# A change to a kernel

A Trainium2 kernel in raw Bass. Each change is traced through the code before it is run; then its result is given, and at the end why.

## The inputs

From the reference program:

~~~python
kernel_name = 'mk_decoder_preln_d2_seqx_r4_f83c89'
~~~

The reference program's inputs, by name, type and shape:

~~~text
x: float32 [16, 256, 256]
ctx_1024: float32 [16, 77, 256]
L0_attn_Wq_w: float32 [256, 256]
L0_attn_Wq_b: float32 [256]
L0_attn_Wk_w: float32 [256, 256]
L0_attn_Wk_b: float32 [256]
L0_attn_Wv_w: float32 [256, 256]
L0_attn_Wv_b: float32 [256]
L0_attn_convq_w: float32 [256, 256, 3]
L0_attn_convq_b: float32 [256]
L0_attn_convk_w: float32 [256, 256, 3]
L0_attn_convk_b: float32 [256]
L0_attn_qproj_w: float32 [256, 512]
L0_attn_qproj_b: float32 [256]
L0_attn_kproj_w: float32 [256, 512]
L0_attn_kproj_b: float32 [256]
L0_attn_tau1_w: float32 [512, 1, 3]
L0_attn_tau1_b: float32 [512]
L0_attn_tau2_w: float32 [16, 512, 1]
L0_attn_tau2_b: float32 [16]
L0_attn_del1_w: float32 [512, 1, 3]
L0_attn_del1_b: float32 [512]
L0_attn_del2_w: float32 [16, 512, 1]
L0_attn_del2_b: float32 [16]
L0_attn_out_w: float32 [256, 256]
L0_attn_out_b: float32 [256]
L0_xattn_Wq: float32 [256, 256]
L0_xattn_bq: float32 [256]
L0_xattn_Wk: float32 [256, 256]
L0_xattn_bk: float32 [256]
L0_xattn_Wv: float32 [256, 256]
L0_xattn_bv: float32 [256]
L0_xattn_Wp: float32 [256, 256]
L0_xattn_bp: float32 [256]
L0_ffn_W_router: float32 [8, 256]
L0_ffn_b_router: float32 [8]
L0_ffn_experts_inter: float32 [8, 256, 1024]
L0_ffn_experts_out: float32 [8, 1024, 256]
L1_attn_Wq: float32 [256, 256]
L1_attn_Wk: float32 [256, 256]
L1_attn_Wv: float32 [256, 256]
L1_attn_Wo: float32 [256, 256]
L1_xattn_w_cq: float32 [256]
L1_xattn_b_cq: float32 []
L1_xattn_w_c: float32 [256]
L1_xattn_b_c: float32 []
L1_xattn_w_q: float32 [256]
L1_xattn_b_q: float32 []
L1_xattn_W_l: float32 [256, 1024]
L1_xattn_b_l: float32 [256]
L1_ffn_gate_query: float32 [16, 256]
L1_ffn_log_temp: float32 []
L1_ffn_w1: float32 [16, 256, 1024]
L1_ffn_b1: float32 [16, 1024]
L1_ffn_w2: float32 [16, 1024, 256]
L1_ffn_b2: float32 [16, 256]
~~~

## The kernel

This version passes the check below. Parts that the changes do not touch are left out, as marked.

~~~python
from contextlib import ExitStack
import numpy as np
import concourse.bass as bass
from concourse import mybir
F32 = mybir.dt.float32
F16 = mybir.dt.float16
U32 = mybir.dt.uint32
ALU = mybir.AluOpType
ACT = mybir.ActivationFunctionType
AX = mybir.AxisListType
P = 128
B, S, D = 16, 256, 256
NT = S // P
TILES = B * NT
# ... lines 15 to 17 left out
CTX = 77
TAPS = 3
# ... lines 20 to 38 left out
class Order:
# ... lines 40 to 49 left out
    def restart(self):
        self.wait()
        self.eng.sem_clear(self.sem)
        self.n = 0
# ... lines 54 to 62 left out
        self.before, self.now = before, now
        self.after = None if now is None else now + 1
    def count(self, each, done):
        return self.now * each if done == each else self.before * each + done
def in_pairs(eng, body, n=B // 2):
    with eng.Fori(0, n - 1) as i:
        body(i, eng.snap(i + 1), False)
    body(n - 1, n, True)
def stagger(eng, twins, front, half):
# ... lines 72 to 75 left out
    first, second, last = (Turn(n, n + 1) for n in (0, 1, B // 2 - 1))
    front(twins[0], first)
    both(first, second, None)
    with eng.Fori(1, B // 2 - 1) as i:
        this = Turn(i, eng.snap(i + 1))
        both(this, Turn(this.now, eng.snap(i + 2)), Turn(i - 1, i))
    both(last, None, Turn(last.before - 1, last.before))
    half(twins[1], last, None, None, last)
def value(eng, v):
    return v if isinstance(v, int) else eng.snap(v)
def split_product(pe, out, left, right, first, last):
    for n, (a, b) in enumerate(((0, 0), (0, 1), (1, 0))):
        mm = pe.matmul(out, left[a], right[b], start=first and n == 0, stop=last and n == 2)
# ... lines 89 to 91 left out
def const_table():
# ... lines 93 to 115 left out
    c["spare_row"] = np.concatenate([E0 * CAP0 + k * B * S + tok for k in range(2)], 1)
# ... lines 117 to 364 left out
def first_attention(nc, mem):
    with ExitStack() as ctx:
# ... lines 367 to 378 left out
        twins = []
# ... lines 380 to 410 left out
        with nc.Block() as block:
# ... lines 412 to 572 left out
            def _(act):
# ... lines 574 to 580 left out
                def first_tap(u, i):
                    act.wait_ge(u["x_pad_ready"], i.now)
                    act.wait_ge(u["td_parts_made"], i.before)
                    for c in range(8):
                        ins = act.activation(u.dw_v[:, c, :], u.xp[:, (c // 2) % 2, 0:S], ACT.Identity,
                                             bias=mem.cols[:, dwb + c:dwb + c + 1],
                                             scale=mem.cols[:, dwc + TAPS * c:dwc + TAPS * c + 1])
# ... lines 588 to 594 left out
                def exp_td(u, i):
                    act.wait_ge(u["td_logits"], i.now)
                    act.activation(u.td[:, :], u.td[:, :], ACT.Exp, scale=-1.0).then_inc(u["td_exp"], 1)
# ... lines 598 to 611 left out
                def exponentials(u, i, c):
                    other = i.before if u.p == 0 else i.now
                    for p in range(2):
# ... lines 615 to 619 left out
                        act.activation(probs[c % 4][:, p * 512:(p + 1) * 512], scores_bank(u, c, p), ACT.Exp
# ... lines 621 to 656 left out
            def _(pool):
# ... lines 658 to 664 left out
                with pool.Fori(0, B // 2) as i:
                    this = Turn(i, pool.snap(i + 1))
# ... lines 667 to 669 left out
            def _(dve):
# ... lines 671 to 768 left out
                def front(w, j):
# ... lines 770 to 781 left out
                    order.restart()
                def half(u, i, w, j, w_before):
                    for s in range(8):
                        maximum(u, i, s)
                        if w and s == 0:
                            low_x(w, j)
                        if w and 2 <= s < 6:
                            convolve(w, j, s - 2)
                    stack_maxima(u, i)
                    copy_again(u, i)
                    if w:
                        take_qk(w, j)
                    if w_before:
                        update(twins[1 - u.p], w_before)
                    if w:
                        take_td(w, j)
                        scale_queries(w, j)
                        take_v(w, j)
                    take_weighed(u, i, 0)
                    if w:
                        stack_keys(w, j)
                        stack_queries(w, j)
                    take_weighed(u, i, 1)
                    take_weighed(u, i, 2)
                    if not (isinstance(i.before, int) and i.before == B // 2 - 1):
                        norm(u, Turn(i.now, None))
                    take_weighed(u, i, 3)
                    dve.wait_ge(u["q_stack_ready"], i.now)
                    divide_by_sums(dve, u, i.now, order, u.ring_bank, u.rec, u.on)
                    if w:
                        copy_keys(w, j)
                    else:
                        update(u, i)
                    order.restart()
                stagger(dve, twins, front, half)
def divide_by_sums(dve, u, now, order, o_bank, rec, on, floor=None):
    for t in range(NT):
        o = o_bank[t].rearrange("p (h c) -> p h c", c=32)
        r = rec[:, t * H:(t + 1) * H]
        dve.wait_ge(u[f"o_made{t}"], now)
        if floor is None:
            order.step(dve.reciprocal(r, o[:, :, DH]))
        else:
            order.step(dve.tensor_scalar(r, o[:, :, DH], floor, None, ALU.max))
            order.wait()
            order.step(dve.reciprocal(r, r))
        order.wait()
        ins = dve.tensor_tensor(tiles(on[:, :])[:, t, :].rearrange("p (h d) -> p h d", d=DH), o[:, :, 0:DH],
                                r.unsqueeze(2).to_broadcast([P, H, DH]), ALU.mult)
    ins.then_inc(u["on_ready"], 1)
def cross_attention(nc, mem, dram):
    with ExitStack() as ctx:
        sig = Signals(nc, ctx)
        NX = P + 8
        w_q, w_kv, w_o = (tiles(mem.w(n), KT) for n in ("x_q", "x_kv", "x_out"))
        def heads(a):
            return a.rearrange("p (h d) -> p h d", d=DH)
        twins = []
        for p in range(2):
            def sb(name, cols, dt=F32):
                return ctx.enter_context(nc.sbuf_tensor(f"b_{name}{p}", [P, cols], dt))
            u = Twin(sig, p)
            u.bank = mem.banks[4 * p:4 * p + 4]
            u.xn, u.q = sb("xn", W2), sb("q", W2)
            u.xn_t, u.q_t, u.o_t, u.c_t = sb("xn_t", KT * S), sb("q_t", KT * S), sb("o_t", KT * S), sb("c_t", KT * CTX)
            u.k, u.v, u.kv = sb("k", D), sb("v", KT * NX), sb("kv", KT * NX)
            u.kpeak, u.qpeak, u.rec = sb("kpeak", H), sb("qpeak", NT * H), sb("rec", NT * H)
            u.o, u.tmp = sb("o", W2), sb("tmp", W2)
            u.c_v, u.v_v, u.kv_v, u.xt_v, u.qt_v, u.ot_v = (tiles(t[:, :], KT)
                                                            for t in (u.c_t, u.v, u.kv, u.xn_t, u.q_t, u.o_t))
            u.weigh_bank = (u.bank[3], u.bank[0])
            twins.append(u)
        with nc.Block() as block:
            @block.sync
            def _(sp):
                with sp.Fori(0, B // 2) as i:
                    for u in twins:
                        sp.wait_ge(u["kv_projected"], i)
                        sp.dma_start(u.c_t[:, :], dram["ctx_t"][bass.ds((i * 2 + u.p) * P, P), :]
                                     ).then_inc(u["ctx_loaded"], 16)
# ... lines 862 to 876 stand in the diff
                        transpose_entry(pe, mem, u.bank[1], u.xn[:, :]).then_inc(u["xn_transposed"], 1)
                    for u in twins:
                        pe.wait_ge(u["xn_t_ready"], now)
                        pe.wait_ge(u["x_updated"], i)
                        for t in range(NT):
                            for h in range(KT):
                                mm = pe.matmul(u.bank[2][:, t * D:(t + 1) * D], u.xt_v[:, h, t * P:(t + 1) * P],
                                               w_q[:, h, :], start=h == 0, stop=h == KT - 1)
                        mm.then_inc(u["q_projected"], 1)
                    for u in twins:
                        pe.wait_ge(u["k_ready"], now)
                        pe.wait_ge(u["v_ready"], now)
                        for h in range(KT):
                            mm = pe.matmul(u.bank[3][:, h * NX:(h + 1) * NX], u.k[0:CTX, h * P:(h + 1) * P],
                                           u.v_v[0:CTX, h, :], start=True, stop=True)
                        mm.then_inc(u["kv_made"], 1)
                    for u in twins:
                        pe.wait_ge(u["q_ready"], now)
                        transpose_entry(pe, mem, u.bank[0], u.q[:, :]).then_inc(u["q_transposed"], 1)
                    for u in twins:
                        pe.wait_ge(u["q_t_ready"], now)
                        pe.wait_ge(u["kv_ready"], now)
                        for t in range(NT):
                            for h in range(KT):
                                mm = pe.matmul(u.weigh_bank[t][:, h * NX:(h + 1) * NX], u.qt_v[:, h, t * P:(t + 1) * P],
                                               u.kv_v[:, h, :], start=True, stop=True)
                        mm.then_inc(u["weighed"], 1)
# ... lines 904 to 909 stand in the diff
                            for h in range(KT):
# ... lines 911 to 928 stand in the diff
                        act.wait_ge(u["q_transposed"], now)
                        act.activation(u.q_t[:, :], u.bank[0], ACT.Copy).then_inc(u["q_t_ready"], 1)
# ... lines 931 to 936 stand in the diff
                for u in twins:
                    dve.memset(u.v_v[:, :, P:NX], 1.0)
                def shift(u, x, peak, rows, name):
                    n = x.shape[1] // DH
                    order.wait()
                    order.step(dve.tensor_reduce(peak[0:rows, :], heads(x), AX.X, ALU.max))
                    order.wait()
                    dve.tensor_tensor(heads(x), heads(x), peak[0:rows, :].unsqueeze(2).to_broadcast([rows, n, DH]),
                                      ALU.subtract).then_inc(u[name + "_shifted"], 1)
                def scale(u, x, peak, rows, name, now):
                    n = x.shape[1] // DH
                    dve.wait_ge(u[name + "_exp"], now)
                    order.step(dve.tensor_reduce(peak[0:rows, :], heads(x), AX.X, ALU.add))
                    order.wait()
                    order.step(dve.reciprocal(peak[0:rows, :], peak[0:rows, :]))
                    order.wait()
                    dve.tensor_tensor(heads(x), heads(x), peak[0:rows, :].unsqueeze(2).to_broadcast([rows, n, DH]),
                                      ALU.mult).then_inc(u[name + "_ready"], 1)
                def norm(i):
# ... lines 956 to 964 stand in the diff
                        for h in range(KT):
                            ins = dve.tensor_tensor(u.v_v[0:CTX, h, 0:P], u.bank[0][0:CTX, D + h * P:D + (h + 1) * P],
# ... lines 967 to 972 stand in the diff
                        for t in range(NT):
                            ins = dve.tensor_tensor(u.q[:, t * D:(t + 1) * D], u.bank[2][:, t * D:(t + 1) * D],
# ... lines 975 to 982 stand in the diff
                        dve.wait_ge(u["kv_made"], now)
                        dve.wait_ge(u["weighed"], i)
                        for h in range(KT):
                            ins = dve.tensor_tensor(u.kv_v[:, h, :], u.bank[3][:, h * NX:(h + 1) * NX],
                                                    mem.const("head_block"), ALU.mult)
                        ins.then_inc(u["kv_ready"], 1)
                    if not last:
                        norm(now)
                    for u in twins:
                        dve.wait_ge(u["weighed"], now)
                        dve.wait_ge(u["o_transposed"], i)
                        for t in range(NT):
                            nd, r = tiles(u.weigh_bank[t][:, 0:KT * NX], KT), tiles(u.rec[:, t * H:(t + 1) * H], KT)
                            order.step(dve.reciprocal(r, nd[:, :, P:NX]))
                        order.wait()
                        for t in range(NT):
                            nd, r = tiles(u.weigh_bank[t][:, 0:KT * NX], KT), tiles(u.rec[:, t * H:(t + 1) * H], KT)
                            for h in range(KT):
                                ins = dve.tensor_tensor(heads(u.o[:, t * D + h * P:t * D + (h + 1) * P]),
                                                        heads(nd[:, h, 0:P]),
                                                        r[:, h, :].unsqueeze(2).to_broadcast([P, 8, DH]), ALU.mult)
                        order.step(ins)
# ... lines 1005 to 1015 stand in the diff
    with ExitStack() as ctx:
        def sb(name, cols, dt=F32, c=ctx):
            return c.enter_context(nc.sbuf_tensor("c_" + name, [P, cols], dt))
        idx = [sb(f"scatter{k}", TILES, U32) for k in range(2)]
        with ExitStack() as early:
            xnorm = sb("xnorm", TILES * D, c=early)
            logits = sb("logits", TILES * E0, c=early)
            router_logits(nc, mem, xnorm, logits)
            choose_experts(nc, mem, logits, idx, mem.slot, mem.choice_weight)
            scatter_rows(nc, mem, dram, xnorm, idx)
        expert_blocks(nc, mem, dram)
def router_logits(nc, mem, xnorm, logits):
    with ExitStack() as ctx:
        sig = Signals(nc, ctx)
        xn, xn_t = ([ctx.enter_context(nc.sbuf_tensor(f"c_{n}{p}", [P, W2], F32)) for p in range(2)]
                    for n in ("xn", "xn_t"))
        bank, w_r, xt_v = mem.banks, tiles(mem.w("router"), KT), [tiles(t[:, :], KT) for t in xn_t]
        NE = NT * E0
        with nc.Block() as block:
            @block.tensor
            def _(pe):
                with pe.Fori(0, B // 2) as i:
                    now = pe.snap(i + 1)
                    for p in range(2):
                        pe.wait_ge(sig[f"xn_ready{p}"], now)
                        pe.wait_ge(sig[f"xn_t_ready{p}"], i)
                        transpose_entry(pe, mem, bank[p], xn[p][:, :]).then_inc(sig[f"xn_transposed{p}"], 1)
                    for p in range(2):
                        pe.wait_ge(sig[f"xn_t_ready{p}"], now)
                        pe.wait_ge(sig[f"logits_ready{p}"], i)
                        for t in range(NT):
                            for h in range(KT):
                                mm = pe.matmul(bank[2 + p][:, t * E0:(t + 1) * E0], xt_v[p][:, h, t * P:(t + 1) * P],
                                               w_r[:, h, :], start=h == 0, stop=h == KT - 1)
                        mm.then_inc(sig[f"logits_made{p}"], 1)
            @block.scalar
            def _(act):
                with act.Fori(0, B // 2) as i:
                    now = act.snap(i + 1)
                    for p in range(2):
                        act.wait_ge(sig[f"xn_transposed{p}"], now)
                        act.wait_ge(sig[f"logits_made{p}"], i)
                        act.activation(xn_t[p][:, :], bank[p], ACT.Copy).then_inc(sig[f"xn_t_ready{p}"], 1)
            @block.gpsimd
            def _(pool):
                with pool.Fori(0, B // 2) as i:
                    now = pool.snap(i + 1)
                    for p in range(2):
                        pool.wait_ge(sig[f"xn_ready{p}"], now)
                        settle(pool, sig)
                        pool.tensor_copy(xnorm[:, bass.ds((i * 2 + p) * W2, W2)], xn[p][:, :]
                                         ).then_inc(sig[f"xn_kept{p}"], 1)
            @block.vector
            def _(dve):
                def norm(i):
                    for p in range(2):
                        dve.wait_ge(sig[f"xn_transposed{p}"], i)
                        dve.wait_ge(sig[f"xn_kept{p}"], i)
                        normalize(dve, mem, value(dve, i * 2 + p), xn[p][:, :]).then_inc(sig[f"xn_ready{p}"], 1)
                def pair(i, now, last):
                    if not last:
                        norm(now)
                    for p in range(2):
                        dve.wait_ge(sig[f"logits_made{p}"], now)
                        for t in range(NT):
                            ins = dve.tensor_tensor(logits[:, bass.ds((i * 2 + p) * NE + t * E0, E0)],
                                                    bank[2 + p][:, t * E0:(t + 1) * E0], mem.row("router"), ALU.add)
                        ins.then_inc(sig[f"logits_ready{p}"], 1)
                norm(0)
                in_pairs(dve, pair)
def choose_experts(nc, mem, logits, idx, gidx, wgt):
    with ExitStack() as ctx:
        sig = Signals(nc, ctx)
        NE = TILES * E0
        def sb(name, cols):
            return ctx.enter_context(nc.sbuf_tensor("c_" + name, [P, cols], F32))
        w, cand, rest = sb("w", NE), sb("cand", NE), sb("rest", NE)
        sel = [sb(f"sel{k}", NE) for k in range(2)]
        chosen, total, upto, pos, keep, prod = (sb(n, NE) for n in ("chosen", "total", "upto", "pos", "keep", "prod"))
        red = sb("red", TILES)
# ... lines 1096 to 1105 left out
        with nc.Block() as block:
            @block.scalar
            def _(act):
                act.wait_ge(sig["shifted"], 1)
                act.activation(w[:, :], w[:, :], ACT.Exp).then_inc(sig["exp_done"], 1)
# ... lines 1111 to 1180 left out
def each_expert(eng, count, step):
    with eng.Fori(0, count // 2 - 1) as i:
        for p in range(2):
            step(p, Turn(eng.snap(i * 2 + p), eng.snap(i * 2 + p + 1)), 2)
# ... lines 1185 to 1335 left out
def linear_attention(nc, mem, dram):
    with ExitStack() as ctx:
# ... lines 1338 to 1345 left out
        twins = []
# ... lines 1347 to 1373 left out
        with nc.Block() as block:
            @block.tensor
            def _(pe):
# ... lines 1377 to 1388 left out
                def project_v(u, i):
                    pe.wait_ge(u["x_updated"], i.before)
                    for t in range(NT):
                        for h in range(KT):
                            mm = pe.matmul(u.high[:, t * D:(t + 1) * D], u.xt_v[:, h, t * P:(t + 1) * P],
                                           w_qkv[:, h, QK:QK + D], start=h == 0, stop=h == KT - 1)
                    mm.then_inc(u["v_made"], 1)
                def first_tile(u, i):
                    pe.wait_ge(u["v_ready"], i.now)
                    pe.wait_ge(u["phi_ready"], i.now)
                    for h in range(KT):
                        mm = pe.matmul(u.high[:, h * 2 * P:(h + 1) * 2 * P], u.phi_v[:, 0, D + h * P:D + (h + 1) * P],
                                       u.v_v[:, 0, 8 * h:8 * h + 8, :], start=True, stop=True)
                    mm.then_inc(u["kv_made"], 1)
                    for h in range(KT):
                        mm = pe.transpose(u.low[:, h * P:(h + 1) * P], u.phi_v[:, 1, h * P:(h + 1) * P],
                                          mem.const("ident"))
                    mm.then_inc(u["q1_made"], 1)
                def turn_stacks(u, i):
                    pe.wait_ge(u["q_stack_ready"], i.now)
                    transpose_stack(pe, mem, u.ring_bank[0], u.q_stack, 0).then_inc(u["q_t_made0"], 1)
                    transpose_stack(pe, mem, u.ring_bank[1], u.q_stack, 1).then_inc(u["q_t_made1"], 1)
                    pe.wait_ge(u["k_stack_ready"], i.now)
                    pe.wait_ge(u["kv_ready"], i.now)
                    transpose_stack(pe, mem, u.high, u.k_stack, 0).then_inc(u["k_t_made0"], 1)
                    pe.wait_ge(u["q1_ready"], i.now)
                    transpose_stack(pe, mem, u.low, u.k_stack, 1).then_inc(u["k_t_made1"], 1)
                def multiply(u, i, s):
                    t, f = divmod(s, 2)
                    if s == 0:
                        for n in range(NT):
                            pe.wait_ge(u[f"q_t_ready{n}"], i.now)
                            pe.wait_ge(u[f"k_t_ready{n}"], i.now)
                    for p in range(2):
                        if s:
                            pe.wait_ge(u["masked"], i.count(8, 2 * s - 1 + p))
                        part = slice(STACK * p, STACK * (p + 1))
                        for c in range(4):
                            mm = pe.matmul(u.ring_bank[p][:, c * P:(c + 1) * P],
                                           u.kt_v[part, 4 * f + c, t * P:(t + 1) * P],
                                           u.qt_v[part, 4 * f + c, t * P:(t + 1) * P], start=True, stop=True)
                        mm.then_inc(u["multiplied"], 1)
                def weigh(u, i, s):
                    t, f = divmod(s, 2)
                    pe.wait_ge(u["masked"], i.count(8, 2 * s + 2))
                    for g in (2 * f, 2 * f + 1):
                        out = u.o_bank[t][:, g * P:(g + 1) * P]
                        if t == 1:
                            pe.matmul(out, u.kv_v[:, f, (g % 2) * P:(g % 2 + 1) * P], u.q1_v[:, f, :], start=True,
                                      stop=False, skip_group_check=True)
                        for r in range(4):
                            hd = 4 * g + r
                            c, p = (hd % 8) // 2, hd % 2
                            mm = pe.matmul(out[32 * r:32 * r + 32, :], u.v_v[:, t, hd, :],
                                           prods[s][:, (p * 4 + c) * P:(p * 4 + c + 1) * P], start=t == 0, stop=True,
                                           tile_position=(0, 32 * r), skip_group_check=True)
                    mm.then_inc(u["weighed"], 1)
                def turn_weighed(u, i):
                    pe.wait_ge(u["masked"], i.count(8, 8))
                    for t in range(NT):
                        pe.wait_ge(u[f"o_t_ready{t}"], i.now)
                        for g in range(4):
                            mm = pe.transpose(u.ring_bank[t][:, g * P:(g + 1) * P], u.o_t_v[:, t, g, :],
                                              mem.const("ident"))
                        mm.then_inc(u[f"o_made{t}"], 1)
                def turn_o(u, i):
                    pe.wait_ge(u["on_ready"], i.now)
                    transpose_entry(pe, mem, u.low, u.on[:, :]).then_inc(u["on_transposed"], 1)
                def output(u, i):
                    pe.wait_ge(u["on_t_copied"], i.now)
                    for t in range(NT):
                        for h in range(KT):
                            mm = pe.matmul(u.high[:, t * D:(t + 1) * D], u.ont_v[:, h, t * P:(t + 1) * P],
                                           w_o[:, h, :], start=h == 0, stop=h == KT - 1)
                    mm.then_inc(u["out_made"], 1)
                def front(w, j):
                    turn_x(w, j)
                    for t in range(NT):
                        project_qk(w, j, t)
                    project_v(w, j)
# ... lines 1469 to 1477 stand in the diff
                    multiply(u, i, 2)
                    weigh(u, i, 0)
                    if w:
                        project_qk(w, j, 1)
                    multiply(u, i, 3)
                    weigh(u, i, 1)
                    if w:
                        project_v(w, j)
                    weigh(u, i, 2)
                    weigh(u, i, 3)
                    turn_weighed(u, i)
                    turn_o(u, i)
                    if w:
                        first_tile(w, j)
                    output(u, i)
                    if w:
                        turn_stacks(w, j)
                stagger(pe, twins, front, half)
            @block.scalar
            def _(act):
                act.preload_act_table(ACT.Exp)
                def deviation(u, i):
                    act.wait_ge(u["var_ready"], i.now)
                    act.activation(u.std, u.var, ACT.Sqrt).then_inc(u["std_ready"], 1)
                def copy_x(u, i):
                    act.wait_ge(u["xn_transposed"], i.now)
                    act.wait_ge(u["v_made"], i.before)
                    act.activation(u.xn_t[:, :], u.low, ACT.Copy).then_inc(u["xn_t_ready"], 1)
                def copy_v(u, i):
                    act.wait_ge(u["v_made"], i.now)
                    act.wait_ge(u["weighed"], i.count(4, 0))
                    act.activation(u.v_v[:, :, :, 0:DH], u.high.rearrange("p (t h d) -> p t h d", t=NT, d=DH),
                                   ACT.Copy).then_inc(u["v_ready"], 1)
                def exp_neg(u, i):
                    act.wait_ge(u["neg_ready"], i.now)
                    act.activation(u.neg[:, :], u.neg[:, :], ACT.Exp).then_inc(u["neg_exp"], 1)
                def high_queries(u, i):
                    act.wait_ge(u["phi_ready"], i.now)
                    act.wait_ge(u["k_t_made1"], i.before)
                    for t in range(NT):
                        ins = act.activation(u.qst[:, t, :, 0:2 * DH].rearrange("p a (r d) -> p a r d", r=2),
                                             heads(u.phi_v[:, t, 0:D]).unsqueeze(2).to_broadcast([P, H, 2, DH]), ACT.Copy)
                    ins.then_inc(u["q_hi"], 1)
                def copy_queries(u, i):
                    for t in range(NT):
                        act.wait_ge(u[f"q_t_made{t}"], i.now)
                        act.activation(u.qt_v[:, :, t * P:(t + 1) * P], fp16_bank(u.ring_bank[t]), ACT.Copy
                                       ).then_inc(u[f"q_t_ready{t}"], 1)
                def copy_weighed(u, i, t):
                    act.wait_ge(u["weighed"], i.count(4, 2 * t + 2))
                    act.activation(u.o_t_v[:, t, :, :], u.o_bank[t].rearrange("p (g n) -> p g n", g=4), ACT.Copy
                                   ).then_inc(u[f"o_t_ready{t}"], 1)
                def copy_o(u, i):
                    act.wait_ge(u["on_transposed"], i.now)
                    act.activation(u.on_t[:, :], u.low, ACT.Copy).then_inc(u["on_t_copied"], 1)
                def front(w, j):
                    deviation(w, j)
                    deviation(twins[1], j)
                    copy_x(w, j)
                    copy_v(w, j)
                    exp_neg(w, j)
                    high_queries(w, j)
                    copy_queries(w, j)
                def half(u, i, w, j, w_before):
                    if w:
                        copy_x(w, j)
                    copy_weighed(u, i, 0)
                    if w:
                        copy_v(w, j)
                    copy_weighed(u, i, 1)
                    if w:
                        exp_neg(w, j)
                    copy_o(u, i)
                    if w:
                        high_queries(w, j)
                    if not (isinstance(i.before, int) and i.before == B // 2 - 1):
                        deviation(u, Turn(i.now, i.after))
                    if w:
                        copy_queries(w, j)
                stagger(act, twins, front, half)
            @block.gpsimd
            def _(pool):
# ... lines 1560 to 1583 left out
                for b in range(B):
                    high_keys(b)
                    if b + 2 < B:
                        gather(b + 2)
            @block.vector
            def _(dve):
# ... lines 1590 to 1678 left out
                def front(w, j):
# ... lines 1680 to 1691 left out
                    order.restart()
                def half(u, i, w, j, w_before):
# ... lines 1694 to 1703 left out
                    more = not (isinstance(i.before, int) and i.before == B // 2 - 1)
# ... lines 1705 to 1718 left out
                    order.restart()
                stagger(dve, twins, front, half)
def coattention(nc, mem, dram):
    with ExitStack() as ctx:
# ... lines 1723 to 1727 left out
        twins = []
        for p in range(2):
# ... lines 1730 to 1733 left out
            u.xn, u.xn_t, u.c_t, u.c_n = sb("xn", W2), sb("xn_t", KT * S), sb("c_t", KT * CTX), sb("c_n", D)
            u.sim_w = sb("sim_w", KT * CTX)
            u.a, u.a_t = sb("a", NT * CTX), sb("a_t", S)
# ... lines 1737 to 1745 left out
            u.a_turned = u.bank[3][0:CTX, 0:S]
            u.similar, u.b_out, u.q2c_out = (u.bank[1][:, a:z] for a, z in ((0, 256), (256, 256 + NT), (264, 264 + KT)))
            twins.append(u)
        with nc.Block() as block:
            @block.sync
            def _(sp):
                with sp.Fori(0, B // 2) as i:
                    for u in twins:
# ... lines 1754 to 1757 left out
                        sp.dma_start(u.c_n[0:CTX, :], dram["ctx"][bass.ds(b * CTX, CTX), :]
                                     ).then_inc(u["ctx_loaded"], 16)
            @block.tensor
            def _(pe):
                pe.wait_ge(sig["w_q_ready"], 1)
                with pe.Fori(0, B // 2) as i:
                    now = pe.snap(i + 1)
# ... lines 1765 to 1768 left out
                    for u in twins:
# ... lines 1770 to 1772 left out
                        for t in range(NT):
                            out = u.similar[:, t * CTX:(t + 1) * CTX]
# ... lines 1775 to 1796 left out
                    for u in twins:
                        pe.wait_ge(u["a_t_ready"], now)
                        pe.wait_ge(u["ctx_loaded"], pe.snap(now * 16))
                        pe.wait_ge(u["c2q_ready"], i)
                        for h in range(KT):
                            mm = pe.matmul(u.bank[2][:, h * S:(h + 1) * S], u.c_n[0:CTX, h * P:(h + 1) * P],
                                           u.a_t[0:CTX, :], start=True, stop=True)
# ... lines 1804 to 1826 left out
            def _(act):
                act.preload_act_table(ACT.Exp)
                with act.Fori(0, B // 2) as i:
                    now = act.snap(i + 1)
# ... lines 1831 to 1834 left out
                    for u in twins:
                        act.wait_ge(u["neg_peak_ready"], now)
                        for t in range(NT):
                            ins = act.activation(u.a_v[:, t, :], u.a_v[:, t, :], ACT.Exp, bias=u.neg_peak[:, t:t + 1])
                        ins.then_inc(u["a_exp"], 1)
                    for u in twins:
                        act.wait_ge(u["top_ready"], now)
                        act.wait_ge(u["b_col_made"], i)
                        act.activation(u.e_row[0:1, :], u.peak_row, ACT.Exp, bias=u.top[0:1, :]
# ... lines 1844 to 1849 left out
            def _(dve):
# ... lines 1851 to 1857 left out
                def front(i):
                    for u in twins:
                        dve.wait_ge(u["q2c_made"], i)
                        normalize(dve, mem, value(dve, i * 2 + u.p), u.xn[:, :]).then_inc(u["xn_ready"], 1)
                        dve.wait_ge(u["ctx_t_loaded"], value(dve, (i + 1) * 16))
# ... lines 1863 to 1867 left out
                def pair(i, now, last):
                    for u in twins:
                        dve.wait_ge(u["similar"], now)
                        order.step(dve.tensor_scalar(u.a[:, :], u.similar[:, 0:NT * CTX], b_sum[:, :], None, ALU.add))
# ... lines 1872 to 1880 left out
                    for u in twins:
# ... lines 1882 to 1886 left out
                        dve.tensor_tensor(u.a_v, u.a_v, u.total[:, :].unsqueeze(2).to_broadcast([P, NT, CTX]), ALU.mult
# ... lines 1888 to 1893 left out
                    for u in twins:
                        dve.wait_ge(u["a_transposed"], now)
                        dve.tensor_copy(u.a_t[0:CTX, :], u.a_turned).then_inc(u["a_t_ready"], 1)
# ... lines 1897 to 1911 left out
                    if not last:
                        front(now)
                    for u in twins:
                        residual_add(dve, sig, mem, value(dve, i * 2 + u.p), now, u["out_made"], u.bank[3],
                                     mem.row("l_b"), order, u.tmp[:, :]).then_inc(u["x_updated"], 1)
                    order.restart()
                front(0)
                in_pairs(dve, pair)
GROUPS, EB = 2, B // 2
def sinkhorn_experts(nc, mem, dram, out):
    with ExitStack() as ctx:
# ... lines 1923 to 1926 left out
        with ExitStack() as early:
            logits = sb("logits", B * NT * E1, c=early)
# ... lines 1929 to 1933 left out
def gate_logits(nc, mem, dram, out, logits):
    with ExitStack() as ctx:
# ... lines 1936 to 1941 left out
        with nc.Block() as block:
            @block.sync
            def _(sp):
                sp.dma_start(out.rearrange("(t p) d -> p t d", p=P),
                             tiles(mem.x[:, :], TILES)).then_inc(sig["x_stored"], 16)
                with sp.Fori(0, B // 2) as i:
                    for p in range(2):
                        sp.wait_ge(sig[f"xn_ready{p}"], sp.snap(i + 1))
                        sp.dma_start(dram["tokens"][bass.ds((i * 2 + p) * S, S), :].rearrange("(t p) d -> p t d", p=P),
                                     tiles(xn[p][:, :])).then_inc(sig[f"xn_stored{p}"], 16)
                for p in range(2):
                    sp.wait_ge(sig[f"xn_stored{p}"], 16 * (B // 2))
                sp.wait_ge(sig["x_stored"], 16)
            @block.tensor
            def _(pe):
                with pe.Fori(0, B // 2) as i:
                    now = pe.snap(i + 1)
# ... lines 1959 to 1971 left out
            def _(act):
                act.activation(inv_temp[:, :], mem.row("log_temp"), ACT.Exp).then_inc(sig["temp_ready"], 1)
                with act.Fori(0, B // 2) as i:
                    now = act.snap(i + 1)
# ... lines 1976 to 1980 left out
            def _(dve):
# ... lines 1982 to 1984 left out
                def norm(i):
                    for p in range(2):
                        dve.wait_ge(sig[f"xn_transposed{p}"], i)
                        dve.wait_ge(sig[f"xn_stored{p}"], value(dve, i * 16))
                        normalize(dve, mem, value(dve, i * 2 + p), xn[p][:, :]).then_inc(sig[f"xn_ready{p}"], 1)
                def pair(i, now, last):
                    if not last:
                        norm(now)
                    for p in range(2):
                        dve.wait_ge(sig[f"logits_made{p}"], now)
                        dve.tensor_scalar(logits[:, bass.ds((i * 2 + p) * NE, NE)], bank[2 + p][:, 0:NE],
                                          inv_temp[:, :], None, ALU.mult).then_inc(sig[f"logits_ready{p}"], 1)
                norm(0)
                in_pairs(dve, pair)
def sinkhorn(nc, mem, logits, affinity):
    STEPS, COLS, N = 6, GROUPS * S, B * NT
    with ExitStack() as ctx:
# ... lines 2002 to 2012 left out
        with nc.Block() as block:
            @block.tensor
            def _(pe):
                with pe.Fori(0, STEPS) as i:
                    now = pe.snap(i + 1)
# ... lines 2018 to 2026 left out
            def _(act):
                act.preload_act_table_set("natural_log_exp_and_others")
                with act.Fori(0, STEPS) as i:
                    now = act.snap(i + 1)
                    act.wait_ge(sig["shifted_ready"], now)
                    act.activation(w[:, :], shifted[:, :], ACT.Exp).then_inc(sig["w_ready"], 1)
# ... lines 2033 to 2036 left out
                    for g in range(GROUPS):
                        ins = act.activation(w[:, g * S:(g + 1) * S], by_expert[:, g * S:(g + 1) * S], ACT.Exp,
# ... lines 2039 to 2043 left out
                act.activation(affinity[:, :], t_exp[:, :], ACT.Exp)
            @block.vector
            def _(dve):
# ... lines 2047 to 2056 left out
                with dve.Fori(0, STEPS) as i:
                    now = dve.snap(i + 1)
# ... lines 2059 to 2077 left out
                    order.restart()
# ... lines 2079 to 2357 left out
def decoder(nc, dram, out, only=None):
    with ExitStack() as ctx:
        mem = Memory(nc, ctx)
        dram["slots_in"] = nc.dram_tensor("slots_in", (E0 * CAP0 + 2 * B * S, D), F32).ap()
        dram["slots_out"] = nc.dram_tensor("slots_out", (E0 * CAP0, D), F32).ap()
        dram["tokens"] = nc.dram_tensor("tokens", (B * S, D), F32).ap()
# ... lines 2364 to 2399 left out
def lay_out(i):
# ... lines 2401 to 2438 left out
    return {
# ... lines 2440 to 2443 left out
        "ctx_t": i["ctx_1024"].reshape(B, CTX, KT, P).transpose(0, 3, 2, 1).reshape(B * P, KT * CTX),
        "ctx": i["ctx_1024"].reshape(B * CTX, D),
# ... lines 2446 to 2452 left out
def kernel(**inputs):
# ... lines 2454 to 2459 left out
    out = nc.dram_tensor("out_0", (B * S, D), F32, kind="ExternalOutput").ap()
    decoder(nc, dram, out)
    r = _run(nc, [{"in_" + n: a for n, a in arrays.items()}], core_ids=[0])
    return r.results[0]["out_0"].reshape(B, S, D)
~~~

## The check

Each version is built for the chip and then run in the instruction-level simulator with its race detector on. The run must end, and the outputs must be finite and agree with the reference within bounds. A version can fail by a data race, a semaphore race, a deadlock, NaN or inf, wrong values, a read of memory that it has not written, or a refusal by the build. The simulator fills memory that was never written with NaN and refuses most reads of bytes that still belong to an earlier tile.

## Change 1, to the kernel above

~~~diff
--- before.py
+++ after.py
@@ -862,15 +862,15 @@
             @block.tensor
             def _(pe):
                 pe.wait_ge(mem.sig["later_weights"], 16)
-                with pe.Fori(0, B // 2) as i:
-                    now = pe.snap(i + 1)
-                    for u in twins:
-                        pe.wait_ge(u["ctx_loaded"], pe.snap(now * 16))
+                def project_kv(i):
+                    for u in twins:
+                        pe.wait_ge(u["ctx_loaded"], value(pe, (i + 1) * 16))
                         pe.wait_ge(u["o_ready"], i)
                         for h in range(KT):
                             mm = pe.matmul(u.bank[0][0:CTX, :], u.c_v[:, h, :], w_kv[:, h, :], start=h == 0,
                                            stop=h == KT - 1)
                         mm.then_inc(u["kv_projected"], 1)
+                def pair(i, now, last):
                     for u in twins:
                         pe.wait_ge(u["xn_ready"], now)
                         pe.wait_ge(u["o_t_ready"], i)
@@ -904,6 +904,8 @@
                     for u in twins:
                         pe.wait_ge(u["o_ready"], now)
                         transpose_entry(pe, mem, u.bank[1], u.o[:, :]).then_inc(u["o_transposed"], 1)
+                    if not last:
+                        project_kv(now)
                     for u in twins:
                         pe.wait_ge(u["o_t_ready"], now)
                         for t in range(NT):
@@ -911,18 +913,20 @@
                                 mm = pe.matmul(u.bank[2][:, t * D:(t + 1) * D], u.ot_v[:, h, t * P:(t + 1) * P],
                                                w_o[:, h, :], start=h == 0, stop=h == KT - 1)
                         mm.then_inc(u["out_made"], 1)
+                project_kv(0)
+                in_pairs(pe, pair)
             @block.scalar
             def _(act):
                 act.preload_act_table(ACT.Exp)
-                with act.Fori(0, B // 2) as i:
-                    now = act.snap(i + 1)
+                def exp_keys(i):
+                    for u in twins:
+                        act.wait_ge(u["k_shifted"], value(act, i + 1))
+                        act.activation(u.k[0:CTX, :], u.k[0:CTX, :], ACT.Exp).then_inc(u["k_exp"], 1)
+                def pair(i, now, last):
                     for u in twins:
                         act.wait_ge(u["xn_transposed"], now)
                         act.activation(u.xn_t[:, :], u.bank[1], ACT.Copy).then_inc(u["xn_t_ready"], 1)
                     for u in twins:
-                        act.wait_ge(u["k_shifted"], now)
-                        act.activation(u.k[0:CTX, :], u.k[0:CTX, :], ACT.Exp).then_inc(u["k_exp"], 1)
-                    for u in twins:
                         act.wait_ge(u["q_shifted"], now)
                         act.activation(u.q[:, :], u.q[:, :], ACT.Exp).then_inc(u["q_exp"], 1)
                     for u in twins:
@@ -931,6 +935,10 @@
                     for u in twins:
                         act.wait_ge(u["o_transposed"], now)
                         act.activation(u.o_t[:, :], u.bank[1], ACT.Copy).then_inc(u["o_t_ready"], 1)
+                    if not last:
+                        exp_keys(now)
+                exp_keys(0)
+                in_pairs(act, pair)
             @block.vector
             def _(dve):
                 order = Order(dve, sig["dve_step"])
@@ -956,9 +964,9 @@
                     for u in twins:
                         dve.wait_ge(u["xn_transposed"], i)
                         normalize(dve, mem, value(dve, i * 2 + u.p), u.xn[:, :]).then_inc(u["xn_ready"], 1)
-                def pair(i, now, last):
-                    for u in twins:
-                        dve.wait_ge(u["kv_projected"], now)
+                def keys_values(i):
+                    for u in twins:
+                        dve.wait_ge(u["kv_projected"], value(dve, i + 1))
                         dve.wait_ge(u["kv_made"], i)
                         order.step(dve.tensor_tensor(u.k[0:CTX, :], u.bank[0][0:CTX, 0:D], mem.row("x_kv")[0:CTX, 0:D],
                                                      ALU.add))
@@ -967,6 +975,9 @@
                                                     mem.row("x_kv")[0:CTX, D + h * P:D + (h + 1) * P], ALU.add)
                         ins.then_inc(u["v_ready"], 1)
                         shift(u, u.k[0:CTX, :], u.kpeak, CTX, "k")
+                def pair(i, now, last):
+                    for u in twins:
+                        scale(u, u.k[0:CTX, :], u.kpeak, CTX, "k", now)
                     for u in twins:
                         dve.wait_ge(u["q_projected"], now)
                         dve.wait_ge(u["q_transposed"], i)
@@ -975,8 +986,6 @@
                                                     mem.row("x_q"), ALU.add)
                         order.step(ins)
                         shift(u, u.q[:, :], u.qpeak, P, "q")
-                    for u in twins:
-                        scale(u, u.k[0:CTX, :], u.kpeak, CTX, "k", now)
                     for u in twins:
                         scale(u, u.q[:, :], u.qpeak, P, "q", now)
                     for u in twins:
@@ -1005,11 +1014,14 @@
                         order.wait()
                         dve.wait_ge(u["q_ready"], now)
                         dve.tensor_tensor(u.o[:, :], u.o[:, :], u.q[:, :], ALU.add).then_inc(u["o_ready"], 1)
+                    if not last:
+                        keys_values(now)
                     for u in twins:
                         residual_add(dve, sig, mem, value(dve, i * 2 + u.p), now, u["out_made"], u.bank[2],
                                      mem.row("x_out"), order, u.tmp[:, :]).then_inc(u["x_updated"], 1)
                     order.restart()
                 norm(0)
+                keys_values(0)
                 in_pairs(dve, pair)
 def routed_experts(nc, mem, dram):
     xs, ys = dram["slots_in"], dram["slots_out"]
@@ -1469,9 +1481,9 @@
                     first_tile(w, j)
                     turn_stacks(w, j)
                 def half(u, i, w, j, w_before):
+                    multiply(u, i, 0)
                     if w:
                         turn_x(w, j)
-                    multiply(u, i, 0)
                     multiply(u, i, 1)
                     if w:
                         project_qk(w, j, 0)
~~~

### Trace

1. The hunks, in order.
   - PE, cross_attention: the `u.bank[0]` projection moves into `project_kv(i)`. It is called once before the loop, and again after the `o` transposes when not last. Semaphores: `ctx_loaded`, `o_ready`, `kv_projected`.
   - PE loop form: `Fori(0, B // 2)` becomes `in_pairs(pe, pair)`, seven looped trips and one peeled.
   - ACT: the `u.k` exponential moves into `exp_keys(i)`, called once before and then at the end of each trip but the last. Semaphores: `k_shifted`, `k_exp`.
   - DVE: the bias adds from `u.bank[0]` to `u.k` and `u.v`, plus `shift` on `kpeak`, move into `keys_values(i)`. It is called once before `in_pairs` and then before `residual_add`.
   - DVE: `scale` of `u.k` moves to the head of `pair`, before the query work.
   - linear_attention PE: `multiply(u, i, 0)` (ring bank 0/1) moves ahead of `turn_x(w, j)`.

2. Does the early projection overwrite `bank[0]` while it is in use? Within trip i, `bank[0]` holds the q transpose, then `weigh_bank[1]`. `project_kv(now)` waits `o_ready >= now`. DVE increments `o_ready` in `dve.tensor_tensor(u.o[:, :], u.o[:, :], u.q[:, :], ALU.add)`, after an `order.wait()` that covers the stepped reads of both weigh banks. ACT's read of the transpose is covered by PE's `q_t_ready` wait before weighing. With i = 0, `project_kv(1)` waits for `o_ready` 1. With i = 6, `project_kv(7)` waits for 7, and trip 7 skips it. The bank is free each time.

3. Is the context tile the right one? SP trip i waits `kv_projected >= i` before reloading `c_t`. `project_kv(1)` waits `ctx_loaded >= 32`. SP's second load follows `kv_projected >= 1`, so only one load per twin is in flight, and the full 16 per load means landed data, as the Trainium skill's DMA page states. `project_kv(7)` waits for 128, the sum of eight loads. This closes.

4. Can the next trip's q transpose overwrite `bank[0]` before DVE reads the keys and values? PE waits `k_ready >= now` and `v_ready >= now` in the `kv_made` group before it reaches `q_ready` and the transpose. `v_ready` follows the last v read, and `k_ready` follows the whole k chain. This closes.

5. Can `keys_values(now)` overwrite `u.k` or `u.v` while PE reads them? It waits `dve.wait_ge(u["kv_made"], i)` with the argument equal to `now`. The matmuls reading both operands for the current trip are then complete. `keys_values(0)` waits for 0, a first use with nothing to protect.

6. ACT order: `exp_keys(now)` waits `k_shifted >= now + 1`, after `o_t_ready` has been given for the current trip. DVE reaches `keys_values(now)` after `o_ready`; PE then transposes `o`, runs `project_kv(now)`, and waits for `o_t_ready`. Neither the ACT exponential nor the DVE key work needs `out_made`. DVE's later `residual_add` needs `out_made`, which PE issues without needing `k_exp`. No cross-engine cycle comes from the new positions.

7. Is `kpeak` safe? The unstepped `tensor_tensor` in `shift` increments `k_shifted`. ACT waits on it, gives `k_exp`, and `scale` waits `k_exp` before rewriting `kpeak`. The chain orders the read before the write even across a trip.

8. Next, the DVE step counter. `order = Order(dve, sig["dve_step"])` is followed directly by the memset loop, which takes no step. `norm(0)` contains only waits and `normalize(...)` with an `xn_ready` increment, so before the change the builder counter was unadvanced by visible steps at the loop. `restart` reads `self.wait()`, `self.eng.sem_clear(self.sem)`, `self.n = 0`: the Python count and the hardware semaphore return to zero together. The bodies of `step` and `wait` are left out; the name `n` and its reset beside the clear show it as the target that `wait` waits for.

9. Count what `keys_values(0)` adds. Per twin: one `order.step` on the k add, and one on `tensor_reduce` in `shift`. The v adds and the subtract carry other semaphores. Two twins give four steps, so `n` = 4 and `dve_step` = 4. The text after it is `in_pairs(dve, pair)`; no `order.restart()` stands between. Does something inside reset it? `keys_values` as printed has none, and `in_pairs` enters `eng.Fori(0, n - 1)` and calls `body` once.

10. Trace the loop body, emitted once for seven trips. Its first counted instruction is the `tensor_reduce` in `scale` for twin 0's `u.k`: `n` goes from 4 to 5. The next `order.wait()` is emitted as a wait for 5.
    - Trip 0: `dve_step` is 4 on entry, and the reduce makes it 5. The wait passes. Every later wait also carries the offset of 4, which the hardware value matches. The closing `order.restart()` waits for the full count, then clears to 0.
    - Trip 1: the same instructions run. `scale` waits `k_exp >= 2`, which `exp_keys(1)` supplies from the end of trip 0. The reduce raises `dve_step` from 0 to 1, and the following wait still asks for 5.
    - Only this DVE stream steps the semaphore, and its next step is `dve.reciprocal` behind that wait. The value stays at 1.

11. Does the restart at the end of the body save it? It makes the mismatch: entry value 4 on trip 0, entry value 0 on trips 1 to 6, with one immediate for all. The DVE fronts and halves of first_attention and linear_attention end in `order.restart()`, and `stagger` runs the front and the first halves before it enters its `Fori`, which gives those loops equal entry values. The peeled trip is emitted after `self.n = 0` and would have matched, but it is never reached.

12. What follows the stall? Twin 0's `k_ready` stays at 1. PE stops at `pe.wait_ge(u["k_ready"], now)` with `now` = 2, ACT runs dry at `q_shifted`, and SP cannot get beyond its next `kv_projected` wait. No engine can release DVE.

13. The linear_attention swap: `multiply(u, i, 0)` needs `q_t_ready` and `k_t_ready` of twin u, while `turn_x` serves twin w. ACT issues `copy_queries` for u at the end of the preceding front or half, before the `copy_x(w, j)` that needs `turn_x`. The producer of `k_t_ready` is on left-out lines, so that side stays unsettled. It does not alter step 10.

14. Weighing: the bank, DMA and cross-engine accesses in cross_attention close through `ctx_loaded`, `kv_projected`, `o_ready`, `kv_made`, `v_ready` and `k_exp`. The certain fault is the four-step offset carried into a loop that clears its semaphore each trip. It holds on every schedule and halts DVE in the second trip, before any output is complete. The forecast is a hang, with the hidden body of `Order.wait` as the main reservation.

Verdict before the run: it deadlocks (chance of passing: 4 in 100).

### Result

The version deadlocked.

~~~text
DeadlockException: Deadlock detected!
simulate(): machine quiescent with 16 timeline(s) still parked — deadlock:
  core 0 I-13244: parked on SemWait { wait: SyncWait { sync_type: semaphore, id: 103, ant_name: Some("kv_projected_0_130"), wait_mode: sem_ge_reg, wait_value: None, wait_reg: Some("SP_SP___fori_3885_i_snap_3888") }, receive_overhead_ns: 0 }
  core 0 I-3955: parked on SemWait { wait: SyncWait { sync_type: semaphore, id: 123, ant_name: Some("k_ready_0_148"), wait_mode: sem_ge_reg, wait_value: None, wait_reg: Some("PE_tmp_3928") }, receive_overhead_ns: 12 }
  core 0 I-4111: parked on SemWait { wait: SyncWait { sync_type: semaphore, id: 147, ant_name: Some("q_shifted_0_172"), wait_mode: sem_ge_reg, wait_value: None, wait_reg: Some("Activation_tmp_4104") }, receive_overhead_ns: 8 }
  core 0 I-4184: parked on SemWait { wait: SyncWait { sync_type: semaphore, id: 151, ant_name: Some("dve_step_176"), wait_mode: sem_ge_imm, wait_value: Some(5), wait_reg: None }, receive_overhead_ns: 7 }
[cut]
~~~

## Trying a fix

Steps 8 to 11 found this fault. Instruction I-4184 is the DVE wait on `dve_step` for the immediate 5, which is the four steps of `keys_values(0)` plus the first reduce in `pair`. The loop's entry must have count and semaphore at zero, so `order.restart()` belongs directly after `keys_values(0)`.

~~~diff
--- before.py
+++ after.py
@@ -1023,4 +1023,5 @@
                 norm(0)
                 keys_values(0)
+                order.restart()
                 in_pairs(dve, pair)
 def routed_experts(nc, mem, dram):
~~~

With the restart, every trip enters with count 0 and `dve_step` 0, so the first wait asks for 1 on each trip and the peeled trip matches too. The restart waits only for the four DVE steps already issued, which need `kv_projected` 1 and nothing from inside the loop, so it adds no cycle. The remaining risk is a fault hidden behind the stall: the earlier key work, or the moved `multiply(u, i, 0)`, whose key side rests on left-out lines. Chance of passing: 90 in 100.

The patched version passed the check.

The run confirms that `dve_step` and the builder's count now agree on entry to every trip, and that the key work hoisted to before the loop can stay there. This is a cure and keeps the whole change. The restart adds no order of weight, since the last `order.wait()` in `shift` already covers the four steps. It does not prove the `multiply(u, i, 0)` hunk, which no run tested alone, and the patched version was not run on a chip.

## Why change 1 failed

The deciding rule is in the code: an immediate target inside `Fori` serves every trip, so every trip must enter with the same distance between semaphore value and Python count. In the earlier kernel the key work was inside `pair` and no visible step preceded the loop, so both were at zero on entry. A chip would hang too, since by the code's own arithmetic nothing else raises `dve_step`.

The trace in hindsight. Steps 9 and 10 decided it, and both hold. Step 8 inferred the behaviour of `Order.step` and `Order.wait` from `restart`, because their bodies are left out; the message and the passing run support that reading. The semaphore value of 1 in step 10 is not printed and remains arithmetic. Step 13 left the `multiply(u, i, 0)` swap unsettled because the producer of `k_t_ready` is on left-out lines. The patched version keeps the swap and passes in the simulator, which closes that doubt for the check only.

To carry over. When work that steps a software-counted semaphore is hoisted ahead of a hardware loop whose body ends by clearing it, check that the builder's count and the semaphore are both back at the value with which later trips enter before the body is traced.
